# A change to a kernel

A Trainium2 kernel in raw Bass. Each change is traced through the code before it is run; then its result is given, and at the end why.

## The inputs

From the reference program:

~~~python
kernel_name = 'mk_gnn_resnorm_d2_gnn_r8_fd6dff'
_drawn_inputs = setup_inputs
def setup_inputs(seed: int=0):
    np.random.seed(seed)
    _w = jnp.asarray
    def _rec_inputs():
        import jax
        import jax.numpy as jnp
        _gk = jax.random.key(seed)
        x = -0.0009044 + 1 * jax.random.normal(jax.random.fold_in(_gk, 1), (12500, 16), jnp.float32)
        src = jax.random.randint(jax.random.fold_in(_gk, 2), (400000,), 0, 12500, jnp.int32)
        dst = jax.random.randint(jax.random.fold_in(_gk, 3), (400000,), 0, 12500, jnp.int32)
        _o = jnp.argsort(dst, stable=True)
        src = src[_o]
        dst = dst[_o]
        edge_attr_16 = 0.000189758 + 1.00013 * jax.random.normal(jax.random.fold_in(_gk, 11), (400000, 16), jnp.float32)
        edge_attr_2 = jax.random.uniform(jax.random.fold_in(_gk, 12), (400000, 2), jnp.float32, 0.0, 1)
        return (x, src, dst, edge_attr_16, edge_attr_2)
    x, src, dst, edge_attr_16, edge_attr_2 = _rec_inputs()
    def _L0_gnn_setup():
        import jax, jax.numpy as jnp
        import numpy as np
        N_NODES = 12500
        N_EDGES = 400000
        N_CH = 16
        DT_MIN, DT_MAX = (0.01, 2.0)
        EPS = 1e-06
        key = jax.random.key(seed)
        k1, k2, k3 = jax.random.split(key, 3)
        u = jax.random.normal(k1, (N_NODES, N_CH), dtype=jnp.float32)
        edge_index = jax.random.randint(k2, (2, N_EDGES), 0, N_NODES, dtype=jnp.int64)
        edge_attr = jax.random.uniform(k3, (N_EDGES, 2), dtype=jnp.float32)
        dt = jnp.full((1,), 0.2, dtype=jnp.float32)
        g = jnp.full((1,), 9.81, dtype=jnp.float32)
        return {'u': u, 'edge_index': edge_index, 'edge_attr': edge_attr, 'dt': dt, 'g': g}
    _L0_gnn_all = _L0_gnn_setup()
    _L0_gnn_in = {k: v for k, v in _L0_gnn_all.items() if k in ('dt', 'g')}
    del _L0_gnn_all
    def _L1_gnn_setup():
        import jax, jax.numpy as jnp
        import numpy as np
        N_NODES = 12500
        N_EDGES = 400000
        D_FEAT = 16
        key = jax.random.key(seed)
        k1, k2, k3 = jax.random.split(key, 3)
        x = jax.random.normal(k1, (N_NODES, D_FEAT), dtype=jnp.float32)
        edge_index = jax.random.randint(k2, (2, N_EDGES), 0, N_NODES, dtype=jnp.int64)
        edge_attr = jax.random.normal(k3, (N_EDGES, D_FEAT), dtype=jnp.float32)
        return {'x': x, 'edge_index': edge_index, 'edge_attr': edge_attr}
    _L1_gnn_all = _L1_gnn_setup()
    _L1_gnn_in = {k: v for k, v in _L1_gnn_all.items() if k in ()}
    del _L1_gnn_all
    return {'x': x, 'src': src, 'dst': dst, 'edge_attr_16': edge_attr_16, 'edge_attr_2': edge_attr_2, 'L0_gnn_dt': _L0_gnn_in['dt'], 'L0_gnn_g': _L0_gnn_in['g']}
def setup_inputs(seed=0):
    import zlib
    import numpy as np
    out = dict(_drawn_inputs(seed))
    spreads = {}
    factors = {}
    for name, (base, spread) in spreads.items():
        noise = np.random.default_rng([zlib.crc32(name.encode()), seed]).standard_normal(out[name].shape)
        drawn = base * np.exp(spread * noise) if base else spread * noise
        out[name] = jnp.asarray(drawn.astype(out[name].dtype))
    for name, factor in factors.items():
        out[name] = (out[name] * factor).astype(out[name].dtype)
    return out
~~~

## The kernel

This version passes the check below. Parts that the changes do not touch are left out, as marked.

~~~python
import concourse.bass as bass
from concourse import mybir
from contextlib import ExitStack
def gnn_kernel(nc, x, src, dst, edge_attr_16, edge_attr_2, dt_in, g_in, out):
    f32, bf16, f16, i32 = mybir.dt.float32, mybir.dt.bfloat16, mybir.dt.float16, mybir.dt.int32
    ALU = mybir.AluOpType
    ACT = mybir.ActivationFunctionType
    AX = mybir.AxisListType.X
    ds = bass.ds
    P = 128
    NODES, F = x.shape
    EDGES = src.shape[0]
    J = 25
    CH = P * J
    C = EDGES // CH
    assert C * CH == EDGES and C % 2 == 1 and C <= P and C >= 7
    LO = P // F
    HI = -(-NODES // LO)
    HB = -(-HI // 32) * 8
    HCOL = 4 * HB
    WIN = 112
    SPL = 3
    HLV = 2
    V = 2 * F + 2
    ONE = V - 1
    PADN = NODES + 140
    XR = 125
    XC = NODES // XR
    HT = -(-HI // P)
    FULLH = NODES // LO // P
    SIXTEENS = XR // 16 * 16
    RING, LEAD = 13, 12
    assert XR == C
    assert NODES <= 1 << 14 and WIN == 16 * 7
    EPS = 1e-5
    xparts_d = nc.dram_tensor("xparts_d", [PADN, SPL * F], bf16, kind="Internal").ap()
    rel_d = nc.dram_tensor("rel_d", [C, CH], f16, kind="Internal").ap()
# ... lines 38 to 42 left out
    with ctx:
        def sb(name, shape, dt):
            return ctx.enter_context(nc.sbuf_tensor(name, shape, dt))
        def pb(name, shape, dt):
            return ctx.enter_context(nc.psum_tensor(name, shape, dt))
        def sem(name):
            return ctx.enter_context(nc.semaphore(name))
# ... lines 50 to 60 left out
        more_rel = sb("more_rel", [P, J], f32)
# ... lines 62 to 69 left out
        SPREAD = J * HLV * LO * F
# ... lines 71 to 76 left out
        left = sb("left", [P, J, ONE], f32)
        pay = sb("pay", [P, J, F + 1], f32)
        parts = sb("parts", [P, J, SPL, V], bf16)
        halves = sb("halves", [P, J, HLV, F], f16)
# ... lines 81 to 97 left out
        before = sb("before", [P, P], f32)
# ... lines 99 to 112 left out
        PER = 10
        TPB = 512 * 4 // (P * 2)
# ... lines 115 to 119 left out
        CLEAR = (2 * XC * F, 2 * XC * F + CH)
# ... lines 121 to 137 left out
        dve_step = sem("dve_step")
# ... lines 139 to 181 left out
        more_b = sem("more_b")
        more_dhot = sem("more_dhot")
        more_sum = sem("more_sum")
        x_fin_clear = sem("x_fin_clear")
        x_fin_loaded = sem("x_fin_loaded")
        src_done = sem("src_done")
        src_in = [sem("src_in_act"), sem("src_in_dve")]
        centred = sem("centred")
        squared = sem("squared")
        fin_dst = sem("fin_dst")
        fin_count = sem("fin_count")
        attr_ready = sem("attr_ready")
        fin_ps = sem("fin_ps")
        fin_free = sem("fin_free")
        var_ready = sem("var_ready")
        std_ready = sem("std_ready")
        out_ready = sem("out_ready")
        out_done = sem("out_done")
        block = ctx.enter_context(nc.Block())
        PAIRS = (C - 3) // 2
        def bc(ap, axis, n):
            u = ap.unsqueeze(axis)
            shape = list(u.shape)
            shape[axis] = n
            return u.to_broadcast(shape)
        def later(base, g, first):
            return nc.s_assert_within(base + (g - first + 1) * WIN, 0, NODES - 1,
                                      skip_runtime_bounds_check_because="windows are counted up to the one that holds the greatest dst")
        def further_span(eng, c):
            return nc.values_load_multi_w_load_instructions(more_tab[0:1, ds(c, 2)], engines=[eng.engine], min_val=0, max_val=C * (NODES // WIN))[1]
        def further_in(eng, span, body):
            first, last = span
            with eng.If(last > first):
                with eng.Fori(first, last) as g:
                    body(g, first)
        HALF = LO // 2
        turned_src = ps_src[:, :, :].rearrange("p q (h m) -> p (q h) m", m=P)
        def fin_bank(h, half):
            return [ps_x[:, 0, :], ps_x[:, 1, :], ps_x[:, 2, :], ps_w][h % 2 * 2 + half]
        big = fin_mem
        NF = HT * P
        sum_f = big[:, 0:HT * LO * V].rearrange("p (h l v) -> p h l v", h=HT, l=LO)
        rest_v = hi_hot[:, :, :].rearrange("p r c -> p (r c)").bitcast(f32)
        src_t = rest_v[:, 0:HCOL]
        u_all = rest_v[:, HCOL:HCOL + NF].rearrange("p (h m) -> p h m", h=HT)
        tmp_all = rest_v[:, HCOL + NF:HCOL + 2 * NF].rearrange("p (h m) -> p h m", h=HT)
        attr = dst_hots[:, :].bitcast(f32)[:, 0:NF].rearrange("p (h m) -> p h m", h=HT)
        known = nodes_mem[:, :].bitcast(f32)[:, 0:NF].rearrange("p (h m) -> p h m", h=HT)
        stat = big[:, HT * LO * V:HT * LO * V + 5 * HT * LO]
        H2 = HT // 2
        def stats(q, i=None):
            lo, hi = {None: (0, HT), 0: (0, H2), 1: (H2, HT)}[i]
            return stat[:, q * HT * LO + lo * LO:q * HT * LO + hi * LO]
        assert H2 <= 8 and HT - H2 <= 8
        TURN_AT, PART_AT = 3, 7
        TAIL = NODES * F - FULLH * P * P
        TROW, TCOL = TAIL // P, TAIL % P
        SUM_AT, ROWS_AT = 11, 0
        FIVES = J // 5
        EARLY = 3
        LATE_AT = {2: 1, 3: 1, 8: 2}
        PIECES = {0: ["x_of_dst"], 1: ["x_in", "rel2"], 4: ["window"], 5: ["diff", "dst_hot"], 6: ["attr_left", "dst_hot"], 7: ["pay", "lo"],
                  8: ["dst_hot"], 9: ["scale", "dst_hot"], 10: ["scaled", "attr_parts"], 11: ["left", "dst_hot"], 12: ["parts"], 14: ["dst_rel"],
                  15: ["spread"], 16: ["spread"], 18: ["spread"], 19: ["spread"], 22: ["spread"], 23: ["spread"], 24: ["slope"]}
        FIRST_PIECES = {0: ["dst_rel", "slope"]}
        SECOND_PIECES = {0: ["attr_left", "rel2"] + ["dst_hot"] * 5 + ["attr_parts", "dst_rel", "x_of_dst", "x_in", "lo", "diff", "pay", "scale", "scaled", "left", "parts",
                            "slope"] + ["spread"] * 6}
        FIRST_HALF = ["dst_rel", "slope"]
        A_STEPS, B_STEPS, W_STEPS = 2, 19, 1
        NSTEP = A_STEPS + B_STEPS + W_STEPS
        HOTS_FREE, HOTS_READY = 5, 2
        def slot(j):
            return j % RING
        @block.sync
        def _(sp):
            def load_src(c, b):
                sp.dma_start(src_i[:, b, :], src_v[ds(c, 1), :, :].rearrange("o p j -> (o p) j")).then_inc(src_loaded[b], 16)
            def load_dst(c, b):
                sp.dma_start(dst_i[:, b, :], dst_v[ds(c, 1), :, :].rearrange("o p j -> (o p) j")).then_inc(dst_loaded[b], 16)
            def load_a2(c, b):
                sp.dma_start(a2[:, b, :], a2_v[ds(c, 1), :, :].rearrange("o p j -> (o p) j")).then_inc(a2_loaded[b], 16)
            def load_a16(c, b):
                sp.dma_start(a16[:, b, :], a16_v[ds(c, 1), :, :].rearrange("o p j -> (o p) j")).then_inc(a16_loaded[b], 16)
            def load_rel(c):
                sp.dma_start(rel_all[:, :, :].rearrange("p j e -> p (j e)"), rel_d[ds(c, 1), :].to_broadcast([P, CH])).then_inc(rel_loaded, 16)
            def load_window(c):
                base = sp.value_load(base_tab[0:1, ds(c, 1)], min_val=0, max_val=NODES - 1)
                sp.dma_start(xwin[0:WIN, :], xparts_d[ds(base, WIN), :]).then_inc(win_loaded, 16)
            load_src(0, 0)
            dst_rows = dst.rearrange("(c e) -> c e", e=CH)
            sp.dma_start(dst_all[0:SIXTEENS, :], dst_rows[0:SIXTEENS, :]).then_inc(dst_all_loaded, 16)
            sp.dma_start(dst_all[SIXTEENS:C, :], dst_rows[SIXTEENS:C, :]).then_inc(dst_all_loaded, 16)
            load_dst(0, 0)
            load_src(1, 1)
            load_a2(0, 0)
            load_a16(0, 0)
            load_dst(1, 1)
            load_a2(1, 1)
            load_a16(1, 1)
            sp.wait_ge(rel_ready, 1)
            sp.dma_start(rel_d[0:SIXTEENS, :], rel_split[0:SIXTEENS, :]).then_inc(rel_stored, 16)
            sp.dma_start(rel_d[SIXTEENS:C, :], rel_split[SIXTEENS:C, :]).then_inc(rel_stored, 16)
            sp.wait_ge(rel_stored, 32)
            load_rel(0)
            sp.wait_ge(xparts_stored, 64)
            sp.wait_ge(tables_ready, 1)
            load_window(0)
            def reload_src(n, b):
                sp.wait_ge(pay_ready if isinstance(n, int) and n == 0 else lo_ready, n + 1)
                load_src(n + 2, b)
            def reload_edges(m, b):
                sp.wait_ge(dst_rel_ready, m + 1)
                load_dst(m + 2, b)
                sp.wait_ge(x_dst_ready, m + 1)
                load_window(m + 1)
                sp.wait_ge(node_diff_ready, m + 2)
                sp.sem_inc(rel_begun, 1)
                load_rel(m + 2)
                sp.wait_ge(slope_ready, m + 1)
                load_a2(m + 2, b)
                sp.wait_ge(attr_left_ready, m + 1)
                load_a16(m + 2, b)
            sp.wait_ge(node_diff_ready, 1)
# ... lines 305 to 336 left out
        def _(pool):
# ... lines 338 to 341 left out
            def gather(k, b, pace=None, first=None):
                pool.wait_ge(src_loaded[b], k * 16 + 16)
                pool.sem_inc(gather_begun, 1)
                for j in range(J):
                    if pace is not None and j % GROUP == 0:
                        pool.wait_ge(hi_hot_free, pace + j)
                        pool.sem_inc(gather_begun, 1)
                    if first is not None and j % GROUP == 0 and first[j // GROUP] is not None:
                        pool.wait_ge(*first[j // GROUP])
                        pool.sem_inc(gather_begun, 1)
# ... lines 352 to 354 left out
            AHEAD, GROUP = 10, 5
# ... lines 356 to 366 left out
        def _(act):
# ... lines 368 to 386 left out
            def take_turned():
                for q in range(3):
                    nc.scalar.copy(further_node[0:WIN, q * TPB:(q + 1) * TPB, :], turned[0:WIN, q * TPB:(q + 1) * TPB, :])
                return nc.scalar.copy(further_node[0:WIN, J - 1, :], turned_last[0:WIN, :])
            def further_rows(n):
                base = act.value_load(base_tab[0:1, ds(n, 1)], min_val=0, max_val=NODES - 1)
                span = further_span(act, n)
                def more(g, first):
                    act.wait_ge(more_x, g + 1)
                    act.dma_start(xwin_more[0:WIN, :], xparts_d[ds(later(base, g, first), WIN), :]).then_inc(more_loaded, 16)
                    act.wait_ge(more_turned, g + 1)
                    take_turned().then_inc(more_evac, 1)
                further_in(act, span, more)
            def finish(n, k, b, first=False):
                further_rows(n)
                if not first:
                    attr_parts(n, k, b)
                if isinstance(n, int) and n == 0:
                    act.wait_ge(lo_ready, 1)
                    nc.scalar.copy(lo_rows[:, :, :, :], bc(lo_hot[:, :, :], 3, F)).then_inc(lo_rows_ready, 1)
                act.wait_ge(pay_ready, n + 1)
                nc.scalar.copy(parts[:, :, 0, 0:F + 1], pay[:, :, :]).then_inc(part0_ready, 1)
                act.wait_ge(scaled_ready, n + 1)
                if not (isinstance(n, int) and n == 0):
                    act.wait_ge(spread_ready, n * FIVES)
                nc.scalar.copy(halves[:, :, 0, :], scaled[:, :, :]).then_inc(half0_ready, 1)
                act.wait_ge(left_ready, n + 1)
                nc.scalar.copy(parts[:, :, 1, 0:F + 1], left[:, :, 0:F + 1]).then_inc(part1_ready, 1)
                if not (isinstance(n, int) and n == 0):
                    act.wait_ge(lo_ready, n + 1)
                    nc.scalar.copy(lo_rows[:, :, :, :], bc(lo_hot[:, :, :], 3, F)).then_inc(lo_rows_ready, 1)
            def attr_parts(m, k, b, first=False):
                act.wait_ge(a16_loaded[b], k * 16 + 16)
                if not first:
                    act.wait_ge(window_done, m)
                nc.scalar.copy(parts[:, :, 0, F + 1:2 * F + 1], a16[:, b, :].rearrange("p (j f) -> p j f", f=F)).then_inc(attr0_ready, 1)
                act.wait_ge(attr_left_ready, m + 1)
                nc.scalar.copy(parts[:, :, 1, F + 1:2 * F + 1], left[:, :, F + 1:2 * F + 1]).then_inc(attr1_ready, 1)
            def node_hot(m, b):
                act.wait_ge(rel_loaded, m * 16 + 16)
                if not (isinstance(m, int) and m == 0):
                    act.wait_ge(x_dst_ready, m)
                nc.scalar.activation(node_of_dst[:, :, :], rel_all[:, :, :], ACT.Abs, bias=row_neg[:, 0:1], scale=1.0).then_inc(node_diff_ready, 1)
                act.wait_ge(node_diff_ready, m + 1)
                nc.scalar.activation(node_of_dst[:, :, :], node_of_dst[:, :, :], ACT.Relu, bias=ones[:, 0:1], scale=-1.0).then_inc(node_hot_ready, 1)
# ... lines 432 to 454 left out
            def half(t, i):
                return t[:, 0:H2, :] if i == 0 else t[:, H2:HT, :]
# ... lines 457 to 464 left out
        def _(pe):
# ... lines 466 to 472 left out
            def turn(hots):
                for j in range(J):
                    last = nc.tensor.transpose(turned[0:WIN, j, :] if j < 3 * TPB else turned_last[0:WIN, :], hots[:, j, :], ident_b[:, :])
                return last
            def take_row(nodes, window, j):
                return nc.tensor.matmul(ps_x[:, j // PER, (j % PER) * SPL * F:(j % PER + 1) * SPL * F],
                                        nodes[0:WIN, j, :], window, start=True, stop=True)
            def take_rows(nodes, window):
                for j in range(J):
                    last = take_row(nodes, window, j)
                return last
            def take_sum(hots, j):
                return nc.tensor.matmul(ps_w[0:SPL * V, 0:WIN], parts[:, j, :, :].rearrange("p k v -> p (k v)"),
                                        hots[:, j, :], start=(j == 0), stop=(j == J - 1))
            def sums(hots):
                for j in range(J):
                    last = take_sum(hots, j)
                return last
            def x_of_dst(m):
                pe.wait_ge(win_loaded, m * 16 + 16)
                pe.wait_ge(node_hot_ready, m + 1)
                take_rows(node_of_dst, xwin[0:WIN, :]).then_inc(x_dst_ready, 1)
            def further_rows(n):
                span = further_span(pe, n)
                def more(g, first):
                    pe.wait_ge(more_hot, g + 1)
                    turn(more_node).then_inc(more_turned, 1)
                    pe.wait_ge(more_loaded, g * 16 + 16)
                    pe.wait_ge(more_evac, g + 1)
                    take_rows(further_node, xwin_more[0:WIN, :]).then_inc(more_x, 1)
                further_in(pe, span, more)
                return span
            def window_sums(n, span, first=False):
                pe.wait_ge(dst_hot_ready, n + 1)
                pe.wait_ge(parts_ready, n + 1)
                if not first:
                    pe.wait_ge(win_added, n)
                sums(dst_of_node).then_inc(win_sum_ready, 1)
                further_sums(span)
            def further_sums(span):
                def more(g, first):
                    pe.wait_ge(more_dhot, g + 1)
                    sums(more_node).then_inc(more_sum, 1)
                further_in(pe, span, more)
            def first_matmul(out_bank, weights, moving, stop):
                return nc.tensor.matmul(out_bank, weights, moving, start=False, stop=stop)
            def matmul_again(out_bank, weights, moving, stop):
                return nc.tensor.add_instruction(mybir.InstMatmult(
                    name=nc.get_next_instruction_name(), engine=pe.engine, start_tensor_calc=False, stop_tensor_calc=stop,
                    tile_size=(P, P), tile_position=(0, 0), ldweights=False,
                    ins=[pe.lower_ap(moving), pe.lower_ap(weights)], outs=[pe.lower_ap(out_bank)]))
            def tile(c, j, stop, does_sums, does_rows):
                if j % HOTS_READY == 0:
                    pe.wait_ge(hi_hot_ready, c * J + j + min(HOTS_READY, J - j))
                for k in range(HLV):
                    weights = spread[:, j, k, :, :].rearrange("p l f -> p (l f)")
                    for q in range(4):
                        last = (matmul_again if q else first_matmul)(ps_src[:, q, 0:HB], weights, hi_hot[:, slot(j), q * HB:(q + 1) * HB],
                                                                     stop and k == HLV - 1)
                    if k == HLV - 1:
                        last.then_inc(hi_hot_free, 1)
                    first, count = (0, 1) if k == 0 else (1, 2)
                    for s in range((j - SUM_AT) * 3 + first, (j - SUM_AT) * 3 + first + count):
                        if does_sums and 0 <= s < J:
                            one = take_sum(dst_of_node, s)
                            if s == J - 1:
                                one.then_inc(win_sum_ready, 1)
                    r = (j - ROWS_AT) * 2 + k
                    if does_rows and 0 <= r < J:
                        one = take_row(node_of_dst, xwin[0:WIN, :], r)
                        if r == J - 1:
                            one.then_inc(x_dst_ready, 1)
            def turn_sums(h):
                n = min(P, HCOL - h * P)
                if h == 0:
                    pe.wait_ge(win_added, C)
                if h >= 2:
                    pe.wait_ge(fin_free, h - 1)
                for l in range(LO):
                    last = nc.tensor.transpose(fin_bank(h, l // HALF)[0:n, (l % HALF) * SPL * V:(l % HALF + 1) * SPL * V],
                                               dst_sum[0:SPL * V, h * P * LO + l:h * P * LO + l + (n - 1) * LO + 1:LO],
                                               ident[0:SPL * V, 0:SPL * V])
                last.then_inc(fin_dst, 1)
            def stage(c, finish, begin):
                if finish:
                    span = further_rows(c + 1)
                for j in range(J):
                    if j % 5 == 0:
                        pe.wait_ge(spread_ready, c * FIVES + (j // 5 + 1))
                    if j == SUM_AT and finish:
                        pe.wait_ge(dst_hot_ready, c + 2)
                        pe.wait_ge(parts_ready, c + 2)
                        pe.wait_ge(win_added, c + 1)
                    if j == ROWS_AT and begin:
                        pe.wait_ge(win_loaded, c * 16 + 48)
                        pe.wait_ge(node_hot_ready, c + 3)
                        pe.wait_ge(x_dst_added, c + 2)
                    tile(c, j, not finish and j == J - 1, finish, begin)
                    if j == SUM_AT + (J - 1) // 3 and finish:
                        further_sums(span)
                    if not finish and 0 <= j - TURN_AT < HT:
                        turn_sums(j - TURN_AT)
            pe.wait_ge(tables_ready, 1)
            x_of_dst(0)
            span = further_rows(0)
            pe.wait_ge(x_dst_added, 1)
            x_of_dst(1)
            window_sums(0, span, first=True)
            with pe.Fori(0, C - 2) as i:
# ... lines 582 to 593 left out
        def _(dve):
            v = nc.vector
            count = [0]
            def step(ins):
                count[0] += 1
                ins.then_inc(dve_step, 1)
            def settle(base=0):
                dve.wait_ge(dve_step, base + count[0])
            v.memset(zeros[:, :], 0.0).then_inc(zeros_ready, 1)
            step(v.memset(ones[:, :], 1.0))
# ... lines 604 to 614 left out
            v.tensor_scalar(row_neg[:, :], row_i[:, :], -1.0, None, ALU.mult).then_inc(row_neg_ready, 1)
            settle()
            step(v.memset(lim[:, 3:4], EPS))
            step(v.memset(parts[:, :, 0, ONE:ONE + 1], 1.0))
            step(v.tensor_scalar(ident[:, :], col_f[:, :], row_f[:, 0:1], None, ALU.is_equal))
            step(v.tensor_scalar(ident_b[:, :], col_f[:, :], row_f[:, 0:1], None, ALU.is_equal))
            step(v.tensor_scalar(before[:, :], col_f[:, :], row_f[:, 0:1], None, ALU.is_gt))
            settle()
            xr = x_rows.rearrange("p (n f) -> p n f", f=F)
            dve.wait_ge(x_loaded, 32)
            dve.wait_ge(xpart0_ready, 1)
            v.tensor_tensor(x_rest, xr, x_split[:, :, 0, :], ALU.subtract).then_inc(xrest_ready, 1)
            dve.wait_ge(dst_all_loaded, 32)
            step(v.tensor_reduce(lim[0:C, 0:1], dst_all, AX, ALU.min))
            dve.wait_ge(xrest_ready, 1)
            dve.wait_ge(xpart1_ready, 1)
            v.tensor_tensor(x_split[:, :, 2, :], x_rest, x_split[:, :, 1, :], ALU.subtract).then_inc(xparts_ready, 1)
            settle()
            v.tensor_scalar(rel_split.rearrange("c (j p) -> c j p", p=P), dst_all.rearrange("c (p j) -> c j p", j=J),
                            lim[0:C, 0:1], None, ALU.subtract).then_inc(rel_ready, 1)
            v.tensor_reduce(lim[0:C, 1:2], dst_all, AX, ALU.max).then_inc(dst_max_ready, 1)
            dve.wait_ge(dst_max_ready, 1)
            step(v.tensor_tensor(more_i[0:C, 0:1], lim[0:C, 1:2], lim[0:C, 0:1], ALU.subtract))
            step(v.tensor_scalar(base_diag[0:C, 0:C], ident[0:C, 0:C], lim[0:C, 0:1], None, ALU.mult))
            settle()
            step(v.tensor_single_scalar(more_i[0:C, 1:2], more_i[0:C, 0:1], 4, ALU.arith_shift_right))
            settle()
            step(v.tensor_single_scalar(more_i[0:C, 0:1], more_i[0:C, 1:2], 9363, ALU.mult))
            settle()
            step(v.tensor_single_scalar(more_i[0:C, 1:2], more_i[0:C, 0:1], 16, ALU.arith_shift_right))
            settle()
            v.tensor_copy(more_f[0:C, :], more_i[0:C, 1:2]).then_inc(tab_sum, 1)
            dve.wait_ge(tab_sum, 2)
            step(v.tensor_copy(base_tab[0:1, 0:C], ps_w[0:1, 0:C]))
            step(v.tensor_copy(more_tab[0:1, 0:C + 1], ps_w[0:1, P:P + C + 1]))
            settle()
            v.tensor_copy(base_all[:, 0:C], ps_w[:, 2 * P:2 * P + C]).then_inc(tables_ready, 1)
            dve.wait_ge(tables_ready, 1)
            by_stage = stage_tab[:, :].rearrange("o (s q) -> o q s", q=4)
            step(v.tensor_copy(by_stage[:, 0, 1:C + 1], more_tab[0:1, 0:C]))
            step(v.tensor_copy(by_stage[:, 1, 0:C + 1], more_tab[0:1, 0:C + 1]))
            step(v.tensor_copy(by_stage[:, 2, 0:C], more_tab[0:1, 1:C + 1]))
            step(v.tensor_copy(by_stage[:, 3, 1:C + 1], base_tab[0:1, 0:C]))
            settle()
            start = count[0]
            def x_dst_add(out_t):
                for q in range(3):
                    n = min(PER, J - q * PER)
                    yield v.tensor_reduce(out_t[:, q * PER:q * PER + n, :],
                                          ps_x[:, q, 0:n * SPL * F].rearrange("p (j k f) -> p j f k", k=SPL, f=F), AX, ALU.add)
            done = {}
            def load_stage(s):
                before_last, last, after, base = nc.values_load_multi_w_load_instructions(
                    stage_tab[0:1, ds(s * 4, 4)], engines=[dve.engine], min_val=0, max_val=max(C * (NODES // WIN), NODES - 1))[1]
                done["window"] = (before_last, last)
                done["span"] = (last, after)
                done["base"] = base
            def finish(n, k, b, piece, base_step):
                def settle_here(mark=None):
                    dve.wait_ge(dve_step, base_step + (count[0] if mark is None else done[mark]))
                if piece == "x_of_dst":
                    load_stage(n)
                    span = done["span"]
                    dve.wait_ge(x_dst_ready, n + 1)
                    dve.wait_ge(dst_rel_ready, n + 1)
                    for ins in x_dst_add(x_dst):
                        step(ins)
                    step(v.tensor_scalar(more_rel[:, :], dst_rel[:, b, :], 0.0, None, ALU.add))
                    done["x"] = count[0]
                    def more(g, first):
                        settle_here()
                        dve.wait_ge(more_a, g * 5 + 1)
                        v.tensor_scalar(more_rel[:, :], more_rel[:, :], float(-WIN), None, ALU.add).then_inc(more_a, 1)
                        dve.wait_ge(more_a, g * 5 + 2)
                        v.tensor_tensor(more_node[:, :, :], bc(more_rel[:, :], 2, WIN), bc(col_f[:, 0:WIN], 1, J), ALU.is_equal).then_inc(more_hot, 1)
                        dve.wait_ge(more_x, g + 2)
                        for ins in x_dst_add(x_dst_more):
                            ins.then_inc(more_a, 1)
                        dve.wait_ge(more_a, g * 5 + 5)
                        v.tensor_tensor(x_dst[:, :, :], x_dst[:, :, :], x_dst_more[:, :, :], ALU.add).then_inc(more_a, 1)
                    further_in(dve, span, more)
                if piece == "attr_parts":
                    dve.wait_ge(attr_left_ready, n + 1)
                    dve.wait_ge(attr1_ready, n + 1)
                    v.tensor_tensor(parts[:, :, 2, F + 1:2 * F + 1], left[:, :, F + 1:2 * F + 1], parts[:, :, 1, F + 1:2 * F + 1], ALU.subtract)
                if piece == "lo":
                    if isinstance(n, int) and n == 0:
                        dve.wait_ge(src_loaded[0], 16)
                    step(v.tensor_single_scalar(lo_i[:, :], src_i[:, b, :], LO - 1, ALU.bitwise_and))
                    step(v.tensor_single_scalar(hi_i[:, :], src_i[:, b, :], LO.bit_length() - 1, ALU.logical_shift_right))
                    settle_here()
                    step(v.tensor_copy(hi_f[:, b, :], hi_i[:, :]))
                    v.tensor_tensor(lo_hot[:, :, :], bc(lo_i[:, :], 2, LO), bc(col_i[:, 0:LO], 1, J), ALU.is_equal).then_inc(lo_ready, 1)
                if piece == "x_in":
                    settle_here("x")
                    dve.wait_ge(more_a, done["span"][1] * 5 + 1)
                    dve.sem_inc(x_dst_added, 1)
                if piece == "diff":
                    dve.wait_ge(gathered[b], (k + 1) * 16 * J)
                    xs = x_src[:, b, :].rearrange("p (j f) -> p j f", f=F)
                    step(v.tensor_tensor(x_dst[:, :, :], x_dst[:, :, :], xs, ALU.subtract))
                if piece == "pay":
                    settle_here()
                    v.tensor_tensor(pay[:, :, 0:F], x_dst[:, :, :], bc(w[:, :], 2, F), ALU.mult).then_inc(pay_ready, 1)
                if piece == "scale":
                    dve.wait_ge(pay_ready, n + 1)
                    step(v.tensor_reduce(top[:, :], pay[:, :, 0:F], AX, ALU.max, apply_absolute_value=True))
                    settle_here()
                    step(v.tensor_single_scalar(top[:, :].bitcast(i32), top[:, :].bitcast(i32), 0x7F800000, ALU.bitwise_and))
                    settle_here()
                    step(v.tensor_scalar(top[:, :].bitcast(i32), top[:, :].bitcast(i32), float(15 << 23), None, ALU.max))
                    settle_here()
                    step(v.tensor_scalar(unscale[:, :].bitcast(i32), top[:, :].bitcast(i32), -1.0, float(268 << 23), ALU.mult, ALU.add))
                    done["unscale"] = count[0]
                    step(v.tensor_scalar(scale[:, b, :].bitcast(i32), top[:, :].bitcast(i32), float(-(14 << 23)), None, ALU.add))
                if piece == "scaled":
                    settle_here("unscale")
                    v.tensor_tensor(scaled[:, :, :], pay[:, :, 0:F], bc(unscale[:, :], 2, F), ALU.mult).then_inc(scaled_ready, 1)
                if piece == "left":
                    dve.wait_ge(part0_ready, n + 1)
                    v.tensor_tensor(left[:, :, 0:F + 1], pay[:, :, :], parts[:, :, 0, 0:F + 1], ALU.subtract).then_inc(left_ready, 1)
                if piece == "parts":
                    dve.wait_ge(scaled_ready, n + 1)
                    dve.wait_ge(half0_ready, n + 1)
                    step(v.tensor_tensor(halves[:, :, 1, :], scaled[:, :, :], halves[:, :, 0, :], ALU.subtract))
                    done["half1"] = count[0]
                    dve.wait_ge(left_ready, n + 1)
                    dve.wait_ge(part1_ready, n + 1)
                    v.tensor_tensor(parts[:, :, 2, 0:F + 1], left[:, :, 0:F + 1], parts[:, :, 1, 0:F + 1], ALU.subtract).then_inc(parts_ready, 1)
                if piece == "rel2":
                    dve.wait_ge(dst_rel_ready, n + 1)
                    step(v.tensor_copy(dst_rel2[:, :, :], bc(dst_rel[:, b, :], 2, 2)))
                    done["rel2"] = count[0]
                if piece == "dst_hot":
                    at = done.setdefault(piece, 0)
                    done[piece] += 1
                    five = slice(at * 5, at * 5 + 5)
                    if at == 0:
                        settle_here("rel2")
                        if not (isinstance(n, int) and n == 0):
                            dve.wait_ge(win_sum_ready, n)
                    ins = v.tensor_tensor(dst_of_node[:, five, :].rearrange("p j (n t) -> p j n t", t=2),
# ... lines 757 to 760 left out
                    else:
                        step(ins)
                if piece == "spread":
                    at = done.setdefault(piece, 0)
                    done[piece] += 1
                    if at == 0:
                        settle_here("half1")
                        dve.wait_ge(lo_rows_ready, n + 1)
                    spread_half(n, at // 2, at % 2)
                if piece == "attr_left":
                    attr_left(n, b)
            def attr_left(m, b):
                dve.wait_ge(attr0_ready, m + 1)
                v.tensor_tensor(left[:, :, F + 1:2 * F + 1], a16[:, b, :].rearrange("p (j f) -> p j f", f=F),
                                parts[:, :, 0, F + 1:2 * F + 1], ALU.subtract).then_inc(attr_left_ready, 1)
            def add_window(n, b, base_step):
                span = done["window"]
                base = nc.s_assert_within(done["base"], 0, NODES - 1,
                                          skip_runtime_bounds_check_because="it is the least dst of a chunk")
                dve.wait_ge(win_sum_ready, n + 1)
                if not (isinstance(n, int) and n == 0):
                    dve.wait_ge(win_added, n)
                win = dst_sum[0:SPL * V, ds(base, WIN)]
                v.tensor_tensor(win, win, ps_w[0:SPL * V, 0:WIN], ALU.add).then_inc(win_added, 1)
                step(v.tensor_scalar(more_rel[:, :], dst_rel[:, b, :], 0.0, None, ALU.add))
                def more(g, first):
                    dve.wait_ge(dve_step, base_step + count[0])
                    dve.wait_ge(win_added, n + 1)
                    dve.wait_ge(more_b, g * 2 + 1)
                    v.tensor_scalar(more_rel[:, :], more_rel[:, :], float(-WIN), None, ALU.add).then_inc(more_b, 1)
                    dve.wait_ge(more_b, g * 2 + 2)
                    v.tensor_tensor(more_node[:, :, :], bc(more_rel[:, :], 2, WIN), bc(col_f[:, 0:WIN], 1, J), ALU.is_equal).then_inc(more_dhot, 1)
                    dve.wait_ge(more_sum, g + 1)
                    wn = dst_sum[0:SPL * V, ds(later(base, g, first), WIN)]
                    v.tensor_tensor(wn, wn, ps_w[0:SPL * V, 0:WIN], ALU.add).then_inc(more_b, 1)
                further_in(dve, span, more)
                dve.wait_ge(more_b, span[1] * 2 + 1)
                dve.sem_inc(window_done, 1)
            def spread_half(n, five, q):
                if q == 0 and isinstance(n, int) and n == 0:
                    dve.wait_ge(xparts_stored, 64)
                elif q == 0:
                    dve.wait_ge(hi_hot_free, n * J + (five * 5 + 5 + LEAD - J))
                tiles = slice(five * 5, five * 5 + 5)
                ins = v.tensor_tensor(spread[:, tiles, q, :, :], lo_rows[:, tiles, :, :], bc(halves[:, tiles, q, :], 2, LO), ALU.mult)
                if q == HLV - 1:
                    ins.then_inc(spread_ready, 1)
            def begin(m, k, b, piece, base_step):
                if piece == "dst_rel":
                    dve.wait_ge(dst_loaded[b], k * 16 + 16)
                    v.tensor_scalar(dst_rel[:, b, :], dst_i[:, b, :], base_all[:, ds(m, 1)], None, ALU.subtract).then_inc(dst_rel_ready, 1)
                if piece == "slope":
                    dve.wait_ge(a2_loaded[b], k * 16 + 16)
                    step(v.tensor_scalar(dx[:, :], a2[:, b, 0:2 * J:2], 1e-6, None, ALU.max))
                    dve.wait_ge(dve_step, base_step + count[0])
                    step(v.reciprocal(w[:, :], dx[:, :]))
                    dve.wait_ge(dve_step, base_step + count[0])
                    v.tensor_tensor(pay[:, :, F], a2[:, b, 1:2 * J:2], w[:, :], ALU.mult).then_inc(slope_ready, 1)
            def one_hot(c, b, j):
                if j % HOTS_FREE == 0:
                    dve.wait_ge(hi_hot_free, c * J + j + min(HOTS_FREE, J - j))
                v.tensor_scalar(hi_hot[:, slot(j), :], col_h[:, :], hi_f[:, b, j:j + 1], scale[:, b, j:j + 1],
                                ALU.is_equal, ALU.mult).then_inc(hi_hot_ready, 1)
            def late(c, j):
                for _ in range(LATE_AT.get(j, 0)):
                    at = done.setdefault("late", 0)
                    done["late"] += 1
                    spread_half(c, EARLY + at // 2, at % 2)
            def steps_before(c):
                return start + A_STEPS + (A_STEPS + B_STEPS) + c * NSTEP
            def stage(c, b, k_next, k_later, tiles, does_begin, base_step, pieces=PIECES):
                count[0] = 0
                done.clear()
                dve.wait_ge(dve_step, base_step)
                for j in range(J):
                    if tiles:
                        one_hot(c, b, j)
                        late(c, j)
                    for piece in pieces.get(j, []):
                        if piece in FIRST_HALF:
                            if does_begin:
                                begin(c + 2, k_later, b, piece, base_step)
                        elif piece == "window":
                            add_window(c, b, base_step)
                        else:
                            finish(c + 1, k_next, 1 - b, piece, base_step)
            stage(-2, 0, 0, 0, False, True, start, FIRST_PIECES)
            dve.wait_ge(sums_clear, 3)
            stage(-1, 1, 0, 0, False, True, start + A_STEPS, SECOND_PIECES)
            with dve.Fori(0, PAIRS) as i:
                stage(i * 2, 0, i, i + 1, True, True, steps_before(i * 2))
                assert count[0] == NSTEP, count
                stage(i * 2 + 1, 1, i + 1, i + 1, True, True, steps_before(i * 2 + 1))
            stage(C - 3, 0, PAIRS, PAIRS + 1, True, True, steps_before(C - 3))
            stage(C - 2, 1, PAIRS + 1, 0, True, False, steps_before(C - 2))
            fin = [0]
            fin_base = steps_before(C - 1) - A_STEPS
            def fstep(ins):
                fin[0] += 1
                ins.then_inc(dve_step, 1)
            def fsettle():
                dve.wait_ge(dve_step, fin_base + fin[0])
            def op(ins):
                fstep(ins)
                fsettle()
            def part_sums(h):
                n = min(P, HCOL - h * P)
                dve.wait_ge(fin_dst, h + 1)
                for half in range(2):
                    last_add = v.tensor_reduce(sum_f[0:n, h, half * HALF:(half + 1) * HALF, :],
                                               fin_bank(h, half)[0:n, 0:HALF * SPL * V].rearrange("p (l k v) -> p l v k", k=SPL, v=V),
                                               AX, ALU.add)
                    fstep(last_add) if half == 0 else last_add.then_inc(fin_free, 1)
            dve.wait_ge(dve_step, fin_base)
            done.clear()
            count[0] = 0
            for j in range(J):
                one_hot(C - 1, 0, j)
                late(C - 1, j)
                if j == 0:
                    load_stage(C)
                    add_window(C - 1, 0, fin_base)
                    fin[0] = count[0]
                    dve.wait_ge(hi_hot_free, (C - 1) * J + LEAD)
                    fstep(v.memset(sum_f[:, HT - 1, :, :], 0.0))
                if j == PART_AT:
                    fsettle()
                if 0 <= j - PART_AT < HT:
                    part_sums(j - PART_AT)
            G = HT * LO
            nodes = lambda t: t.rearrange("p h (l f) -> p (h l) f", f=F)
            sums = sum_f.rearrange("p h l v -> p (h l) v")
            def blocks(t, i):
                return nodes(t if i is None else t[:, 0:H2, :] if i == 0 else t[:, H2:HT, :])
            cnt, mean = stats(2), stats(3)
            k3, x3 = nodes(known), nodes(x_fin)
            fsettle()
            dve.wait_ge(fin_free, HT)
            dve.wait_ge(x_fin_loaded, 16 * (4 + (TCOL > 0)))
            op(v.tensor_scalar(cnt, sums[:, :, ONE], 1.0, None, ALU.max))
            v.reciprocal(cnt, cnt).then_inc(fin_count, 1)
            op(v.tensor_scalar(gdt[:, 2:3], gdt[:, 0:1], 0.01, 2.0, ALU.max, ALU.min))
            op(v.tensor_scalar(gdt[:, 3:4], gdt[:, 2:3], -1.0, None, ALU.mult))
            op(v.tensor_scalar(mean, sums[:, :, F], gdt[:, 1:2], None, ALU.mult))
            op(v.tensor_tensor(k3, sums[:, :, 0:F], x3, ALU.mult))
            op(v.tensor_tensor(k3, k3, bc(mean, 2, F), ALU.add))
            op(v.scalar_tensor_tensor(k3, k3, gdt[:, 3:4], x3, ALU.mult, ALU.add))
            op(v.tensor_tensor(k3, x3, k3, ALU.add))
            dve.wait_ge(src_done, 1)
            dve.wait_ge(hi_hot_free, C * J + LEAD)
            for q in (1, 3):
                v.tensor_copy(src_t[:, q * HB:(q + 1) * HB], ps_src[:, q, 0:HB]).then_inc(src_in[1], 1)
            for i in range(2):
                dve.wait_ge(fin_ps, H2 if i == 0 else HT)
                got = turned_src[:, 0:H2, :] if i == 0 else turned_src[:, 8:8 + HT - H2, :]
                op(v.scalar_tensor_tensor(blocks(tmp_all, i), nodes(got), gdt[:, 2:3], blocks(x_fin, i), ALU.mult, ALU.mult))
                op(v.tensor_tensor(blocks(u_all, i), blocks(known, i), blocks(tmp_all, i), ALU.add))
            for n in range(2):
                if n:
                    dve.wait_ge(attr_ready, 1)
                    for i in range(2):
                        op(v.tensor_tensor(blocks(u_all, i), blocks(u_all, i), blocks(attr, i), ALU.add))
                for i in range(2):
                    op(v.tensor_reduce(stats(3, i), blocks(u_all, i), AX, ALU.add))
                    op(v.tensor_scalar(stats(3, i), stats(3, i), 1.0 / F, None, ALU.mult))
                    v.tensor_tensor(blocks(u_all, i), blocks(u_all, i), bc(stats(3, i), 2, F), ALU.subtract).then_inc(centred, 1)
                for i in range(2):
                    dve.wait_ge(squared, n * 2 + i + 1)
                    v.tensor_reduce(stats(0, i), blocks(tmp_all, i), AX, ALU.add).then_inc(var_ready, 1)
                for i in range(2):
                    dve.wait_ge(std_ready, n * 2 + i + 1)
                    op(v.reciprocal(stats(4, i), stats(1, i)))
                    ins = v.tensor_tensor(blocks(u_all, i), blocks(u_all, i), bc(stats(4, i), 2, F), ALU.mult)
                    op(ins) if n == 0 else ins.then_inc(out_ready, 1)
_INS = ['x', 'src', 'dst', 'edge_attr_16', 'edge_attr_2', 'L0_gnn_dt', 'L0_gnn_g']
def kernel(**inputs):
    import numpy as _np
    import concourse.bacc as _bacc
    from concourse import mybir as _mybir
    from concourse.bass_utils import run_bass_kernel_spmd as _run
    nc = _bacc.Bacc("TRN2", target_bir_lowering=False, num_devices=1)
    arrays, args = {}, []
    for name in _INS:
        a = _np.ascontiguousarray(inputs[name])
        arrays[f"in_{name}_dram"] = a
        args.append(nc.dram_tensor(f"in_{name}_dram", a.shape, _mybir.dt.from_np(a.dtype), kind="ExternalInput").ap())
    out = nc.dram_tensor("out_0_dram", inputs['x'].shape, _mybir.dt.float32, kind="ExternalOutput").ap()
# ... lines 948 to 951 left out
~~~

## The check

Each version is built for the chip and then run in the instruction-level simulator with its race detector on. The run must end, and the outputs must be finite and agree with the reference within bounds. A version can fail by a data race, a semaphore race, a deadlock, NaN or inf, wrong values, a read of memory that it has not written, or a refusal by the build. The simulator fills memory that was never written with NaN and refuses most reads of bytes that still belong to an earlier tile.

## Change 1, to the kernel above

~~~diff
--- before.py
+++ after.py
@@ -240,7 +240,7 @@
         FIVES = J // 5
         EARLY = 3
         LATE_AT = {2: 1, 3: 1, 8: 2}
-        PIECES = {0: ["x_of_dst"], 1: ["x_in", "rel2"], 4: ["window"], 5: ["diff", "dst_hot"], 6: ["attr_left", "dst_hot"], 7: ["pay", "lo"],
+        PIECES = {2: ["x_of_dst"], 3: ["x_in", "rel2"], 4: ["dst_hot"], 5: ["diff"], 6: ["attr_left", "dst_hot"], 7: ["pay", "lo"],
                   8: ["dst_hot"], 9: ["scale", "dst_hot"], 10: ["scaled", "attr_parts"], 11: ["left", "dst_hot"], 12: ["parts"], 14: ["dst_rel"],
                   15: ["spread"], 16: ["spread"], 18: ["spread"], 19: ["spread"], 22: ["spread"], 23: ["spread"], 24: ["slope"]}
         FIRST_PIECES = {0: ["dst_rel", "slope"]}
@@ -673,12 +673,15 @@
                 def settle_here(mark=None):
                     dve.wait_ge(dve_step, base_step + (count[0] if mark is None else done[mark]))
                 if piece == "x_of_dst":
-                    load_stage(n)
+                    if isinstance(n, int) and n == 0:
+                        load_stage(n)
                     span = done["span"]
                     dve.wait_ge(x_dst_ready, n + 1)
                     dve.wait_ge(dst_rel_ready, n + 1)
                     for ins in x_dst_add(x_dst):
                         step(ins)
+                    if "window_rel" in done:
+                        settle_here("window_rel")
                     step(v.tensor_scalar(more_rel[:, :], dst_rel[:, b, :], 0.0, None, ALU.add))
                     done["x"] = count[0]
                     def more(g, first):
@@ -832,6 +835,10 @@
                 count[0] = 0
                 done.clear()
                 dve.wait_ge(dve_step, base_step)
+                if tiles:
+                    load_stage(c + 1)
+                    add_window(c, b, base_step)
+                    done["window_rel"] = count[0]
                 for j in range(J):
                     if tiles:
                         one_hot(c, b, j)
@@ -840,8 +847,6 @@
                         if piece in FIRST_HALF:
                             if does_begin:
                                 begin(c + 2, k_later, b, piece, base_step)
-                        elif piece == "window":
-                            add_window(c, b, base_step)
                         else:
                             finish(c + 1, k_next, 1 - b, piece, base_step)
             stage(-2, 0, 0, 0, False, True, start, FIRST_PIECES)
@@ -874,13 +879,13 @@
             dve.wait_ge(dve_step, fin_base)
             done.clear()
             count[0] = 0
+            load_stage(C)
+            add_window(C - 1, 0, fin_base)
+            fin[0] = count[0]
             for j in range(J):
                 one_hot(C - 1, 0, j)
                 late(C - 1, j)
                 if j == 0:
-                    load_stage(C)
-                    add_window(C - 1, 0, fin_base)
-                    fin[0] = count[0]
                     dve.wait_ge(hi_hot_free, (C - 1) * J + LEAD)
                     fstep(v.memset(sum_f[:, HT - 1, :, :], 0.0))
                 if j == PART_AT:
~~~

### Trace

1. The hunks, in order.
   - `PIECES`: "x_of_dst" moves from tile 0 to 2, "x_in" and "rel2" from 1 to 3, the first "dst_hot" from 5 to 4, and "window" goes. This touches `ps_x`, `x_dst`, `more_rel`, `dst_rel2`, `dst_of_node`.
   - `finish`: `load_stage(n)` runs only for n == 0, and a settle on `window_rel` precedes the `more_rel` write.
   - `stage`: when `tiles`, `load_stage(c + 1)` and `add_window` run before the tile loop (`ps_w`, `dst_sum`, `more_rel`, `win_added`, `window_done`).
   - The dispatch drops the "window" branch.
   - The tail: `load_stage(C)`, `add_window(C - 1, ...)` and `fin[0]` move ahead of the loop.

2. Do the pieces still match the constants? "dst_hot" sits at 4, 6, 8, 9, 11: five, as before. Steps per stage: one in `add_window`, then three reduces and one `more_rel` write, and the rest as before. No `step` call is added or removed, so `NSTEP` = 2 + 19 + 1 = 22 and `assert count[0] == NSTEP` holds. `done["window_rel"]` is 1 and `done["x"]` is 5. In the tail `count[0]` is reset before `add_window`, and `fin[0]` = 1 precedes the memset's `fstep`; `one_hot` and `late` make no step. The totals stay equal.

3. Are the values of `done` there before they are read? Stage -1 has `tiles` False and n = -1 + 1 = 0, an int, so `load_stage(0)` runs in the piece. For stage c >= 0, `load_stage(c + 1)` gives `done["window"]` = (more_tab[c], more_tab[c+1]), `done["span"]` = (more_tab[c+1], more_tab[c+2]) and `done["base"]` = base_tab[c], exactly those that n = c + 1 gave. `done.clear()` runs before it. In the loop n is an expression, so the piece does not load, but `done["span"]` is already set. Tail: `load_stage(C)` gives base_tab[C-1]. These are right.

4. Can the new first wait of a stage hang? `dve.wait_ge(win_sum_ready, n + 1)` with n = c is now met before `one_hot(c, b, 0)`. The increment for chunk c comes in PE stage c-1 where s == 24: (j - 11) * 3 = 24, so j = 19.
   - Tile 19 of stage c-1 needs `hi_hot_ready` up to (c-1)*25 + 20, all issued in DVE stage c-1.
   - It needs `spread_ready` (c-1)*5 + 4. Fives 0 to 2 come in stage c-2, and `late` gives fives 3 and 4 by tile 8 of stage c-1.
   - It needs `dst_hot_ready` and `parts_ready` c+1, from tiles 11 and 12 of DVE stage c-1, and `win_added` c, now from the start of stage c-1.
   - At j == 0 it needs `x_dst_added` c+1, from tile 3 of DVE stage c-1.
   Nothing here is issued in DVE stage c. The wait can be met.

5. Stage 0: `win_sum_ready` >= 1 comes from `window_sums(0, span, first=True)`, which follows `x_of_dst(1)` on the PE. That one needs `node_hot_ready` 2, `win_loaded` 32 and `x_dst_added` 1, which stage -1 gives. Could the chain to `node_hot(1)` need DVE stage 0? In the earlier version DVE waited for `x_dst_ready` 2 after only `one_hot(0, 0, 0)`, whose only printed consumer, PE tile 0 of stage 0, comes after `window_sums`. So the chain cannot need it. Parts of ACT and SP order are left out, but this ordering binds them.

6. Can the later "x_in" hang the PE? PE stage c at j == 0 waits for `x_dst_added` c+2 before its first tile, so DVE must reach tile 3 with no tile of stage c freed.
   - `one_hot` at j = 0 waits for `hi_hot_free` >= 25c + 5. With the lead of 12 that the constants express, 25c - 7 real tiles, none past stage c-1.
   - Tiles 1 to 3 do not wait, as `HOTS_FREE` is 5.
   - `late` at j = 2 runs `spread_half(c, 3, 0)`, waiting for 25c + (15 + 5 + 12 - 25) = 25c + 7, or 25c - 5 real tiles: tile 19 of stage c-1. At j = 3 it is q = 1 with no wait.
   - "x_of_dst" needs `x_dst_ready` c+2, from PE stage c-1 where r = 24, j = 12.
   DVE reaches the increment, and PE goes on. A middle trip (c = 60) gives 1505 and 1507 against at least 1512 when stage 59 ends, so it is met too.

7. Is `more_rel` written twice without order? The window's write is step 1 of the stage. The previous stage's write is covered by `dve.wait_ge(dve_step, base_step)`. Before the second write `settle_here("window_rel")` waits for base_step + 1. Inside the loops, `add_window` ends with the wait on `more_b` before anything else. The new settle orders the pair even where no further window runs.

8. `dst_rel[:, b, :]` in `add_window` holds chunk c. DVE waited for `dst_rel_ready` c+1 in `finish(c)` of stage c-1, and the next writer of that slot is the "dst_rel" piece at tile 14. No hazard arises.

9. `ps_w`: the read by `add_window` comes after `win_sum_ready`; the next `take_sum` waits for `win_added` c+1 at SUM_AT. The Trainium skill warns that two engines on one bank and quadrant at once raise a collision, so this pair matters; the two waits keep them apart. With further windows, `more_sum` and `more_dhot` hand the bank over. In the tail `turn_sums(0)` waits for `win_added` C, now issued before the loop.

10. `window_done` is raised earlier. Its waiter `attr_parts(c+1)` on ACT overwrites `parts[:, :, 0, F + 1:...]`, last read by PE sums of chunk c, and `add_window` waited for those. DVE's `attr_left(c)` read is covered because ACT waited for `attr_left_ready` c+1 in its previous `attr_parts`. The order is kept.

11. First "dst_hot" at tile 4: `settle_here("rel2")` covers "rel2" at tile 3, and `win_sum_ready` n = c+1 protects `dst_of_node` from the PE's reads. "diff" at 5 comes after the settle on "x" in "x_in" at 3. The Trainium skill says a same-engine read after write needs a semaphore on VectorE; both are there. `ps_x` is read after `x_dst_ready` and released after the reduces settle.

12. Do further windows, if an input has them, hang? PE stage c-1 waits in `further_sums` for `more_dhot` of chunk c; DVE now gives it at the start of stage c, before `x_of_dst(c+1)` waits for `more_x` from PE stage c. That is in PE's own order. With 3200 sorted edges at 32 a node, a chunk spans about 100 nodes of 112, so the loops are rarely entered.

13. Tail: `one_hot(C-1, 0, 0)` now follows the window. Its wait on `win_sum_ready` C is met by PE stage C-2 at tile 19, by step 4. The memset of `sum_f` keeps its wait on `hi_hot_free`.

14. No fault was found. The riskiest new access is the pair of `more_rel` writes, closed by `settle_here("window_rel")`; the riskiest wait is `win_sum_ready` at the stage start, closed by DVE stage c-1 supplying all that tile 19 needs. The left-out SP, Pool and ACT order is the remaining doubt. The forecast is a pass.

Verdict before the run: it passes the check (chance of passing: 88 in 100).

### Result

The version passed the check. It also gave the right result on a Trainium2 chip.

## Why change 1 passed

A near version failed with a data race:

~~~text
RaceCondition: Single-core race (core 0)
WRITE(more_rel) without proper synchronization with prior op WRITE(more_rel) which is DVE instruction #79, but this WRITE is only synchronized with DVE instructions through #70.
Prior Instruction I-3122 : DVE TensorScalarPtr out=[dt.float32@more_rel_set:[[25, 128], [1, 25]]] in=[dt.float32@dst_rel_set:[[50, 128], [1, 25]], 0] op0=AluOpType.add reverse0=False op1=AluOpType.bypass reverse1=False apply_transpose=False is_tensor_scalar_addr=False is_scalar_tensor_tensor=False is_tensor_tensor_scan=False negate_second_output=False  update:S[dve_step]++1
[cut]
~~~

From that version to this one:

~~~diff
--- before.py
+++ after.py
@@ -681,4 +681,6 @@
                     for ins in x_dst_add(x_dst):
                         step(ins)
+                    if "window_rel" in done:
+                        settle_here("window_rel")
                     step(v.tensor_scalar(more_rel[:, :], dst_rel[:, b, :], 0.0, None, ALU.add))
                     done["x"] = count[0]
@@ -837,4 +839,5 @@
                     load_stage(c + 1)
                     add_window(c, b, base_step)
+                    done["window_rel"] = count[0]
                 for j in range(J):
                     if tiles:
~~~

The weak place is `more_rel`. The change swaps the order of its two writes within a stage: `add_window` now opens the stage with `step(v.tensor_scalar(more_rel[:, :], dst_rel[:, b, :], 0.0, None, ALU.add))`, and the "x_of_dst" piece at tile 2 writes the same bytes again.

Without the added settle, no unconditional printed wait on `dve_step` stands between the two: the last one, `dve.wait_ge(dve_step, base_step)`, comes before the first write, and the one in the body of a further window runs only where such a window exists. The closing wait of `add_window` is on `more_b`, which the first write does not raise. The passing version records `done["window_rel"] = count[0]`, which is 1, and `settle_here("window_rel")` waits for `base_step + 1` before the second write.

The near version lacks exactly these lines. Its message names a WRITE(more_rel) whose prior write is a `TensorScalarPtr` from `dst_rel_set` with `update:S[dve_step]++1`, and says the new write is synchronized only through #70 while the prior one is #79. The second instruction is not printed; the "x_of_dst" copy is likely, given the lines that differ.

The rule, from the message, is that the race detector wants a wait or an explicit drain even between two DVE instructions that write the same bytes. In the kernel before the change, "x_of_dst" came first, and `settle_here("x")` in "x_in" at tile 1 stood before the window's write at tile 4.

The trace in hindsight. The forecast was right, and step 7 decided it: it named both `more_rel` writes and the wait of `base_step` + 1 that orders them, which the near version's race confirms. Step 4's account of `win_sum_ready` and step 6's of `x_dst_added` hold on recount: 1505 and 1507 against 1512.

Step 7's sentence on `more_b` holds for the loop's writes, of which it speaks; where no further window runs, the first copy is left to the new settle, as the step says.

Step 5 rested partly on left-out ACT and SP order and inferred it from the earlier version. The run settles that doubt: no hang. Step 12's further windows are rarely entered, so how far the run exercised them is not shown.

To carry over. When pieces of a schedule are moved, list each scratch buffer that two pieces write and find the wait that now stands between the writes, since a settle that separated them in the old order may come too late in the new one.
